# A change to a kernel

A Trainium2 kernel in raw Bass. Each change is traced through the code before it is run; then its result is given, and at the end why.

## The inputs

From the reference program:

~~~python
kernel_name = 'mk_gnn_ffn_d4_gnn_r8_067c78'
~~~

The reference program's inputs, by name, type and shape:

~~~text
x: float32 [1250, 512]
src: int32 [40000]
dst: int32 [40000]
L0_gnn_W_l: float32 [512, 512]
L0_gnn_W_r: float32 [512, 512]
L0_gnn_b: float32 [512]
L0_ffn_Wg: float32 [512, 8]
L0_ffn_bg: float32 [8]
L0_ffn_W1: float32 [8, 512, 256]
L0_ffn_b1: float32 [8, 256]
L0_ffn_W2: float32 [8, 256, 512]
L0_ffn_b2: float32 [8, 512]
L0_ffn_Ws1: float32 [512, 256]
L0_ffn_bs1: float32 [256]
L0_ffn_Ws2: float32 [256, 512]
L0_ffn_bs2: float32 [512]
L1_gnn_alpha: float32 []
L1_gnn_W: float32 [512, 512]
L1_gnn_b: float32 [512]
L1_ffn_gate_w: float32 [1, 512, 8]
L1_ffn_experts: float32 [8, 512, 512]
L2_gnn_W_qkv: float32 [1536, 512]
L2_gnn_b_qkv: float32 [1536]
L2_gnn_W_ff: float32 [512, 512]
L2_gnn_b_ff: float32 [512]
L2_ffn_gfc1_w: float32 [512, 512]
L2_ffn_gfc1_b: float32 [512]
L2_ffn_gfc2_w: float32 [8, 512]
L2_ffn_gfc2_b: float32 [8]
L2_ffn_W1: float32 [256, 512]
L2_ffn_b1: float32 [256]
L2_ffn_W2: float32 [512, 256]
L2_ffn_b2: float32 [512]
L2_ffn_ln_g: float32 [512]
L2_ffn_ln_b: float32 [512]
L2_ffn_tv_W1: float32 [8, 256, 512]
L2_ffn_tv_b1: float32 [8, 256]
L2_ffn_tv_W2: float32 [8, 512, 256]
L2_ffn_tv_b2: float32 [8, 512]
L2_ffn_tv_ln_g: float32 [8, 512]
L2_ffn_tv_ln_b: float32 [8, 512]
L3_gnn_wc: float32 [512, 512]
L3_gnn_wn: float32 [512, 512]
L3_gnn_bias: float32 [512]
L3_ffn_router_w: float32 [512, 8]
L3_ffn_router_b: float32 [8]
L3_ffn_gate_up_proj: float32 [8, 512, 2048]
L3_ffn_gate_up_proj_bias: float32 [8, 2048]
L3_ffn_down_proj: float32 [8, 1024, 512]
L3_ffn_down_proj_bias: float32 [8, 512]
~~~

## The kernel

This version passes the check below. Parts that the changes do not touch are left out, as marked.

~~~python
import numpy as np
import concourse.bass as bass
from concourse import mybir
from concourse.alu_op_type import AluOpType as ALU
from contextlib import ExitStack
F32, F16, I32 = mybir.dt.float32, mybir.dt.float16, mybir.dt.int32
ACT = mybir.ActivationFunctionType
AX = mybir.AxisListType
N, D, E = 1250, 512, 8
P, NT = 125, 10
KD = D // 128
EDGES = 40000
# ... lines 13 to 15 left out
class Kernel:
    def __init__(self, nc, dram):
        self.nc, self.d, self.ctx = nc, dram, ExitStack()
        self.layer_sems = None
    def sb(self, name, shape, dt=F32, ctx=None):
        return (ctx or self.ctx).enter_context(self.nc.sbuf_tensor(name, shape, dt))
    def ps(self, name, shape, ctx):
        return ctx.enter_context(self.nc.psum_tensor(name, shape, F32))
    def sem(self, name):
        if self.layer_sems is None:
            return self.ctx.enter_context(self.nc.semaphore(name))
        self.layer_sems.append(self.nc.alloc_semaphore(name))
        return self.layer_sems[-1]
# ... lines 29 to 35 left out
def build_adjacency(k):
    nc, d = k.nc, k.d
    with ExitStack() as ctx:
# ... lines 39 to 44 left out
        iota = k.sb("iota", [P, N], F16, ctx)
# ... lines 46 to 65 left out
        def _(pool):
            nc.gpsimd.memset(k.ident[:], 0.0)
            pool.drain()
            nc.gpsimd.affine_select(out=k.ident[:], in_=k.ident[:], compare_op=ALU.not_equal, fill=1.0, base=0,
                                    pattern=[[-1, 128]], channel_multiplier=1).then_inc(ident_ok, 1)
            nc.gpsimd.memset(one[:], 1.0).then_inc(iota_ok, 1)
            nc.gpsimd.iota(iota[:], pattern=[[1, N]], base=0, channel_multiplier=0,
                           allow_small_or_imprecise_dtypes=True).then_inc(iota_ok, 1)
# ... lines 74 to 112 left out
        def _(pe):
# ... lines 114 to 128 left out
            with pe.Fori(0, G // 2) as gg:
                for u in range(2):
# ... lines 131 to 133 left out
                    with pe.Fori(first, end) as t:
                        i = pe.snap(item, min_val=0, max_val=G * NT)
                        half = pe.snap(i % 2)
# ... lines 137 to 150 left out
        def _(dve):
# ... lines 152 to 169 left out
            dve.sem_inc(acc_free, 2)
            dve.sem_inc(acc_ok, 4)
            dve.sem_inc(group_done, 1)
# ... lines 173 to 183 left out
            with dve.Fori(0, G // 2) as gg:
                for u in range(2):
# ... lines 186 to 190 left out
                    with dve.Fori(first, end) as t:
                        i = dve.snap(item, min_val=0, max_val=G * NT)
                        half = dve.snap(i % 2)
                        dve.wait_ge(acc_ok, i + 5)
                        nc.vector.tensor_tensor(k.adj[:, bass.ds(t, 1), :], k.adj[:, bass.ds(t, 1), :],
                                                acc[:, bass.ds(half, 1), 0:N], ALU.add).then_inc(acc_free, 1)
                        dve.reg_add(item, item, 1)
                        dve.drain()
def tile_cols(t):
    return slice(t * P, (t + 1) * P)
class Norm:
    def __init__(self, k, name, ctx):
# ... lines 203 to 208 left out
        self.var_ok, self.std_ok, self.y_ok, self.yT_ps, self.yT_ok = k.norm_sems
        self.layer, self.base = k.norms, k.norms * NT
        k.norms += 1
    def vector(self, dve):
# ... lines 213 to 223 left out
        with dve.Fori(0, NT) as t:
            nc.vector.tensor_scalar(k.y[:, bass.ds(t, 1), :], k.x[:, bass.ds(t, 1), :],
                                    self.mean_var[:, bass.ds(t, 1), 0], self.rstd[:, bass.ds(t, 1), 0],
                                    ALU.subtract, ALU.mult).then_inc(self.y_ok, 1)
        dve.drain()
    def scalar(self, act):
# ... lines 230 to 232 left out
        for t in range(NT):
            act.wait_ge(self.yT_ps, self.base + t + 1)
            nc.scalar.copy(k.yT[:, :, tile_cols(t)],
                           k.bank[:, 6 + t % 2, 0:KD * P].rearrange("p (f n) -> p f n", f=KD)).then_inc(self.yT_ok, 1)
    def tensor(self, pe):
        nc, k = self.k.nc, self.k
        for t in range(NT):
            pe.wait_ge(self.y_ok, self.base + t + 1)
            if t >= 2:
                pe.wait_ge(self.yT_ok, self.base + t - 1)
# ... lines 243 to 246 left out
def graph_layer(k, name, kind):
    nc, d = k.nc, k.d
    first = kind == "sage"
    with ExitStack() as ctx:
        norm = Norm(k, name, ctx)
# ... lines 252 to 258 left out
        w_in, adjT_ps, adjT_ok, z_ps, z_ok, own_ps, own_ok, pre_ok, sum_ps, h_ok, gate_ok, done = k.graph_sems
        base, own_base, w_base = k.graphs * NT, k.graphs_own * NT, k.graphs * 48
# ... lines 261 to 268 left out
        def _(sp):
            if kind == "sum":
                sp.dma_start(k.adj[:], k.adj_saved).then_inc(k.adj_in, 16)
            sp.dma_start(w_agg[:], d[weights[0]].rearrange("(f p) n -> p f n", p=128)).then_inc(w_in, 16)
            if w_self is not None:
                sp.dma_start(w_self[:], d[weights[1]].rearrange("(f p) n -> p f n", p=128)).then_inc(w_in, 16)
            else:
                sp.dma_start(alpha[:], d["L1_gnn_alpha"].partition_broadcast(P)).then_inc(w_in, 16)
            sp.dma_start(bias[:], d[weights[2]].partition_broadcast(P)).then_inc(w_in, 16)
        @block.tensor
        def _(pe):
# ... lines 280 to 289 left out
            pe.wait_ge(w_in, w_base + 48)
            if first:
                pe.wait_ge(adjT_ok, NT)
            for t in range(NT):
                pe.wait_ge(norm.yT_ok, norm.base + t + 1)
                if t >= 2:
                    pe.wait_ge(z_ok, base + t - 1)
# ... lines 297 to 300 left out
            for t in range(NT):
# ... lines 302 to 308 left out
                pe.wait_ge(z_ok, base + NT)
                if kind == "sum" and t == 0:
                    pe.wait_ge(k.adj_in, 16)
                if t >= 2:
                    pe.wait_ge(h_ok, base + t - 1)
# ... lines 314 to 318 left out
        def _(act):
            if first:
                for s in range(NT):
# ... lines 322 to 325 left out
                    nc.scalar.copy(k.adjT[:, s, 8 * P:N], k.bank[0:P, b + 2, 0:2 * P]).then_inc(adjT_ok, 1)
            norm.scalar(act)
            for t in range(NT):
                act.wait_ge(z_ps, base + t + 1)
                nc.scalar.copy(k.z[0:P, t, :], k.bank[0:P, t % 2, :]).then_inc(z_ok, 1)
            for t in range(NT):
                if w_self is not None:
# ... lines 333 to 335 left out
                    nc.scalar.copy(own[:, t % 2, :], k.bank[0:P, 4 + t % 2, :]).then_inc(own_ok, 1)
# ... lines 337 to 340 left out
        def _(dve):
# ... lines 342 to 344 left out
            dve.wait_ge(w_in, w_base + 48)
# ... lines 346 to 356 left out
            for t in range(NT):
                dve.wait_ge(sum_ps, base + t + 1)
                if w_self is not None:
                    dve.wait_ge(own_ok, own_base + t + 1)
                    nc.vector.scalar_tensor_tensor(out=h[:], in0=k.bank[0:P, 2 + t % 2, :], scalar=scale[:, t, :],
                                                   in1=own[:, t % 2, :], op0=ALU.mult, op1=ALU.add).then_inc(h_ok, 1)
                    dve.wait_ge(h_ok, base + t + 1)
# ... lines 364 to 369 left out
                else:
                    nc.vector.scalar_tensor_tensor(out=h[:], in0=k.bank[0:P, 2 + t % 2, :], scalar=scale[:, t, :],
                                                   in1=bias[:], op0=ALU.mult, op1=ALU.add).then_inc(h_ok, 1)
                    dve.wait_ge(h_ok, base + t + 1)
# ... lines 374 to 377 left out
                dve.wait_ge(done, base + t + 1)
class Router:
    def __init__(self, k, name, w_gate, b_gate, ctx, extra=0):
# ... lines 381 to 386 left out
        self.share = k.sb(f"{name}_share", [P, NT, E + extra], F32, ctx)
# ... lines 388 to 390 left out
        self.above, self.equal = (spare[:, i * table:(i + 1) * table].rearrange("p (t e o) -> p t e o", t=NT, e=E)
                                  for i in range(2))
# ... lines 393 to 396 left out
        self.turn = k.routers
# ... lines 398 to 401 left out
    def gpsimd(self, pool):
# ... lines 403 to 405 left out
        nc.gpsimd.affine_select(out=self.earlier[:], in_=self.earlier[:], compare_op=ALU.is_gt, fill=0.0, base=0,
                                pattern=[[1, E], [-1, E]], channel_multiplier=0).then_inc(self.earlier_ok, 1)
    def tensor_logits(self, pe, norm):
        nc, k = self.k.nc, self.k
        pe.wait_ge(self.gate_in, 32 * self.turn + 32)
        pe.wait_ge(norm.yT_ok, norm.base + NT)
# ... lines 412 to 416 left out
    def scalar_exp(self, act):
        act.wait_ge(self.shift_ok, self.turn + 1)
        self.k.nc.scalar.activation(self.logit[:], self.logit[:], ACT.Exp).then_inc(self.exp_ok, 1)
    def vector(self, dve, chosen_ok=None):
        nc, k, wide = self.k.nc, self.k, [P, NT, E, E]
        dve.wait_ge(self.logit_ps, self.turn + 1)
        dve.wait_ge(self.gate_in, 32 * self.turn + 32)
        dve.wait_ge(self.earlier_ok, self.turn + 1)
# ... lines 425 to 434 left out
        nc.vector.tensor_tensor(self.logit[:], self.logit[:], self.best[:].unsqueeze(2).broadcast_to([P, NT, E]),
                                ALU.subtract).then_inc(self.shift_ok, 1)
# ... lines 437 to 443 left out
        dve.wait_ge(self.exp_ok, self.turn + 1)
# ... lines 445 to 456 left out
        dve.sem_inc(self.share_ok, 1)
    def tensor_shares(self, pe):
        nc, k = self.k.nc, self.k
        pe.wait_ge(self.share_ok, self.turn + 1)
# ... lines 461 to 464 left out
    def scalar_shares(self, act):
        nc, k = self.k.nc, self.k
        act.wait_ge(self.shareT_ps, self.turn + 1)
        nc.scalar.copy(self.shareT[:, 0:8 * P].rearrange("p (b n) -> p b n", b=2), k.bank[0:E + self.extra, 4:6, 0:4 * P])
        nc.scalar.copy(self.shareT[:, 8 * P:N], k.bank[0:E + self.extra, 6, 0:2 * P]).then_inc(self.shareT_ok, 1)
TOKENS = [(0, 417), (417, 417), (834, N - 834)]
def routed_layer(k, name, kind):
# ... lines 472 to 475 left out
    with ExitStack() as ctx:
        norm = Norm(k, name, ctx)
# ... lines 478 to 485 left out
        if gated:
# ... lines 487 to 490 left out
            half = k.sb(f"{name}_half", [128, 2, 417], F32, ctx)
        else:
            hT = k.z[:].rearrange("p t d -> p (t d)")[:, 0:FH * N].rearrange("p (f n) -> p f n", f=FH)
        w1_in = [k.sem(f"{name}_w1_in{u}") for u in range(2)]
        w2_in = [k.sem(f"{name}_w2_in{u}") for u in range(2)]
        b_in, first_done = k.sem(f"{name}_b_in"), k.sem(f"{name}_first_done")
        first_ps, hidden_ok = k.sem(f"{name}_first_ps"), k.sem(f"{name}_hidden_ok")
        out_ps, out_used, bias_ok, sig_ok = (k.sem(f"{name}_{s}") for s in ("out_ps", "out_used", "bias_ok", "sig_ok"))
        added = k.sem(f"{name}_added")
# ... lines 500 to 505 left out
        def _(sp):
# ... lines 507 to 513 left out
            for e in range(2):
                sp.dma_start(w1[:, e], src1[:, e]).then_inc(w1_in[e], 16)
                if e == 0:
                    sp.dma_start(b1[:, 0:E], d["L3_ffn_gate_up_proj_bias_P" if gated else "L0_ffn_b1_P"]).then_inc(b_in, 16)
                    sp.dma_start(b2[0:E], d["L3_ffn_down_proj_bias" if gated else "L0_ffn_b2"]).then_inc(b_in, 16)
                    if not gated:
                        sp.dma_start(b1[:, E:E + 1], d["L0_ffn_bs1_P"]).then_inc(b_in, 16)
                        sp.dma_start(b2[E:E + 1], d["L0_ffn_bs2"].unsqueeze(0)).then_inc(b_in, 16)
                sp.dma_start(w2[:, e], src2[:, e]).then_inc(w2_in[e], 16)
            with sp.Fori(1, E // 2) as h:
                for u in range(2):
# ... lines 525 to 527 left out
                    sp.wait_ge(out_ps, (e - 1) * NT)
                    sp.dma_start(w2[:, u:u + 1], src2[:, bass.ds(e, 1)]).then_inc(w2_in[u], 16)
            if not gated:
                sp.wait_ge(first_done, E - 1)
                sp.dma_start(w1[:, 0], view1(d["L0_ffn_Ws1"])).then_inc(w1_in[0], 16)
                sp.wait_ge(out_ps, (E - 1) * NT)
# ... lines 534 to 538 left out
        def _(pe):
            norm.tensor(pe)
            router.tensor_logits(pe, norm)
            def expert(e, turn, u):
                pe.wait_ge(w1_in[u], turn * 16 + 16)
                for n in range(STEPS):
                    f, (c0, cn) = n // 3, TOKENS[n % 3]
                    pe.wait_ge(hidden_ok, e * STEPS + n + 1)
                    for part in range(2 if gated else 1):
                        b = n % RING1 * (2 if gated else 1) + part
                        for kk in range(KD):
                            col = (part * FH + f) * 128
                            last = nc.tensor.matmul(k.bank[:, b, 0:cn], w1[:, u, kk, col:col + 128],
                                                    k.yT[:, kk, c0:c0 + cn], start=(kk == 0), stop=(kk == KD - 1))
                    last.then_inc(first_ps, 1)
                pe.wait_ge(hidden_ok, (e + 1) * STEPS + RING1)
                pe.wait_ge(w2_in[u], turn * 16 + 16)
                pe.sem_inc(first_done, 1)
                for t in range(NT):
                    pe.wait_ge(out_used, e * NT + t + 1)
                    for f in range(FH):
                        last = nc.tensor.matmul(k.bank[0:P, 4 + (t + 2 * u) % 4, :],
                                                hT[:, f, tile_cols(t)], w2[:, u, f, :],
                                                start=(f == 0), stop=(f == FH - 1))
                    last.then_inc(out_ps, 1)
            with pe.Fori(0, E // 2) as h:
                for u in range(2):
                    expert(h * 2 + u, h, u)
            if not gated:
                expert(E, E // 2, 0)
            pe.wait_ge(out_used, RING2 + (E + extra) * NT)
            router.tensor_shares(pe)
            pe.wait_ge(router.shareT_ok, router.turn + 1)
            pe.wait_ge(b_in, 32 if gated else 64)
            for t in range(NT):
                if t >= 2:
                    pe.wait_ge(added, t - 1)
                nc.tensor.matmul(k.bank[0:P, t % 2, :], router.shareT[:, tile_cols(t)], b2[:],
                                 start=True, stop=True).then_inc(out_ps, 1)
        @block.scalar
        def _(act):
            norm.scalar(act)
# ... lines 581 to 584 left out
            def expert(e, u):
                act.drain()
                bias = b1_gate if gated else b1
                nc.scalar.copy(b1_now[:, u:u + 1, 0:FH], bias[:, bass.ds(e, 1), :])
                act.drain()
                for n in range(STEPS):
                    f, (c0, cn) = n // 3, TOKENS[n % 3]
                    act.wait_ge(first_ps, e * STEPS + n + 1)
                    if gated:
                        nc.scalar.activation(sig[:, n % 2, 0:cn], k.bank[:, n % 2 * 2, 0:cn], ACT.Sigmoid,
                                             bias=b1_now[:, u, f:f + 1], scale=1.702).then_inc(sig_ok, 1)
                    else:
                        nc.scalar.activation(hT[:, f, c0:c0 + cn], k.bank[:, n % 3, 0:cn], ACT.Relu,
                                             bias=b1_now[:, u, f:f + 1]).then_inc(hidden_ok, 1)
            with act.Fori(0, E // 2) as h:
                for u in range(2):
                    expert(h * 2 + u, u)
            if not gated:
                expert(E, 0)
            router.scalar_shares(act)
        @block.vector
        def _(dve):
            norm.vector(dve)
            router.vector(dve)
            if gated:
                dve.wait_ge(b_in, 32)
                nc.vector.tensor_scalar(b1_gate[:], b1[:, :, 0:FH], 1.702, None, ALU.mult)
                nc.vector.tensor_scalar(b1_up[:], b1[:, :, FH:FIN], 1.0, None, ALU.add)
                dve.drain()
                dve.sem_inc(bias_ok, 1)
            dve.sem_inc(hidden_ok, RING1)
            dve.sem_inc(out_used, RING2)
            def expert(e, u):
                if gated:
                    for n in range(STEPS):
                        f, (c0, cn) = n // 3, TOKENS[n % 3]
                        dve.wait_ge(sig_ok, e * STEPS + n + 1)
                        nc.vector.scalar_tensor_tensor(out=half[:, n % 2, 0:cn], in0=k.bank[:, n % 2 * 2, 0:cn],
                                                       scalar=b1[:, bass.ds(e, 1), f], in1=sig[:, n % 2, 0:cn],
                                                       op0=ALU.add, op1=ALU.mult)
                        dve.drain()
                        nc.vector.scalar_tensor_tensor(out=hT[:, f, c0:c0 + cn], in0=k.bank[:, n % 2 * 2 + 1, 0:cn],
                                                       scalar=b1_up[:, bass.ds(e, 1), f], in1=half[:, n % 2, 0:cn],
                                                       op0=ALU.add, op1=ALU.mult).then_inc(hidden_ok, 1)
                dve.drain()
                for t in range(NT):
                    dve.wait_ge(out_ps, e * NT + t + 1)
                    nc.vector.scalar_tensor_tensor(out=k.x[:, t, :], in0=k.bank[0:P, 4 + (t + 2 * u) % 4, :],
                                                   scalar=router.share[:, t, bass.ds(e, 1)], in1=k.x[:, t, :],
                                                   op0=ALU.mult, op1=ALU.add).then_inc(out_used, 1)
            with dve.Fori(0, E // 2) as h:
                for u in range(2):
                    expert(h * 2 + u, u)
            if not gated:
                expert(E, 0)
            dve.drain()
            for t in range(NT):
# ... lines 642 to 647 stand in the diff
        norm = Norm(k, name, ctx)
        w_gate = k.sb(f"{name}_w_gate", [128, KD, E], F32, ctx)
        ones = k.sb(f"{name}_ones", [P, P], F32, ctx)
# ... lines 651 to 689 stand in the diff
            pe.wait_ge(gate_in, 16)
            pe.wait_ge(norm.yT_ok, norm.base + NT)
            for t in range(NT):
                for f in range(KD):
                    last = nc.tensor.matmul(k.bank[0:P, 5, t * E:(t + 1) * E], k.yT[:, f, tile_cols(t)], w_gate[:, f, :],
                                            start=(f == 0), stop=(f == KD - 1))
            last.then_inc(gate_ps, 1)
            pe.wait_ge(ones_ok, 1)
            with pe.Fori(0, SINKHORN) as i:
                pe.wait_ge(scaled, i + 1)
                nc.tensor.matmul(k.bank[0:P, 4, 0:NT * E], ones[:], gate[:].rearrange("p t e -> p (t e)"),
                                 start=True, stop=True).then_inc(col_ps, 1)
            pe.wait_ge(scaled, SINKHORN + 1)
            for t in range(NT):
                last = nc.tensor.transpose(k.bank[0:E, t // 4, (t % 4) * P:(t % 4 + 1) * P], gate[:, t, :],
                                           k.ident[0:P, 0:P])
            last.then_inc(gateT_ps, 1)
            pe.wait_ge(taken_ok, 1)
# ... lines 708 to 724 stand in the diff
            dve.wait_ge(gate_ps, 1)
            nc.vector.tensor_scalar(gate[:], k.bank[0:P, 5, 0:NT * E].rearrange("p (t e) -> p t e", t=NT), 1e-10, None,
                                    ALU.max).then_inc(scaled, 1)
            with dve.Fori(0, SINKHORN) as i:
                dve.wait_ge(col_ps, i + 1)
                nc.vector.tensor_reduce(col[:], k.bank[0:P, 4, 0:NT * E].rearrange("p (t e) -> p e t", t=NT), AX.X, ALU.add)
                dve.drain()
                nc.vector.reciprocal(col[:], col[:])
                dve.drain()
                nc.vector.tensor_tensor(gate[:], gate[:], col[:].unsqueeze(1).broadcast_to([P, NT, E]), ALU.mult)
                dve.drain()
                nc.vector.tensor_reduce(row[:], gate[:], AX.X, ALU.add)
                dve.drain()
                nc.vector.reciprocal(row[:], row[:])
                dve.drain()
                nc.vector.tensor_tensor(gate[:], gate[:], row[:].unsqueeze(2).broadcast_to([P, NT, E]),
                                        ALU.mult).then_inc(scaled, 1)
            dve.wait_ge(gateT_ps, 1)
            for c0, b, cn in ((0, 0, 4 * P), (4 * P, 1, 4 * P), (8 * P, 2, 2 * P)):
                nc.vector.tensor_copy(gateT[:, c0:c0 + cn], k.bank[0:E, b, 0:cn])
                nc.vector.tensor_copy(left[:, c0:c0 + cn], k.bank[0:E, b, 0:cn])
            dve.drain()
            with dve.Fori(0, (TOP - 1) // 8) as i:
                nc.vector.max(top[:], left[:])
                dve.drain()
                nc.vector.match_replace(left[:], top[:], left[:], -1.0)
                dve.drain()
            nc.vector.max(top[:], left[:])
            dve.drain()
            least = top[:, (TOP - 1) % 8:(TOP - 1) % 8 + 1]
            nc.vector.tensor_scalar(equal[:], gateT[:], least, None, ALU.is_equal)
            nc.vector.tensor_scalar(left[:], gateT[:], least, None, ALU.is_gt)
            dve.drain()
            nc.vector.tensor_reduce(above[:, 0:1], left[:], AX.X, ALU.add)
            dve.wait_ge(ones_ok, 1)
            nc.vector.tensor_tensor_scan(count[:], equal[:], zeros[:], 0.0, ALU.add, ALU.add)
            dve.drain()
            nc.vector.tensor_scalar(above[:, 1:2], above[:, 0:1], -1.0, float(TOP), ALU.mult, ALU.add)
            dve.drain()
# ... lines 764 to 772 stand in the diff
            dve.drain()
            nc.vector.tensor_scalar(row[:], row[:], 1.0, None, ALU.add)
            nc.vector.tensor_tensor(share[:], share[:], taken[:], ALU.mult)
            dve.drain()
# ... lines 777 to 793 stand in the diff
def attention_layer(k, name):
    nc, d = k.nc, k.d
    PAIRS, STEPS = HEADS // 2, 2 * NT
    with ExitStack() as ctx:
        norm = Norm(k, name, ctx)
        qT = k.sb(f"{name}_qT", [128, PAIRS, N], F32, ctx)
        kT = k.sb(f"{name}_kT", [128, PAIRS, N], F32, ctx)
        v = k.sb(f"{name}_v", [P, NT, D], F32, ctx)
        work = k.sb(f"{name}_work", [128, KD * 3 * D], F32, ctx)
        w_qkv = work[:].rearrange("p (f n) -> p f n", f=KD)
        prob = work[0:P, 0:2 * N].rearrange("p (b n) -> p b n", b=2)
        probT = work[0:P, 2 * N:4 * N].rearrange("p (b s n) -> p b s n", b=2, s=NT)
        w_ff = qT[:].rearrange("p h n -> p (h n)")[:, 0:KD * D].rearrange("p (f n) -> p f n", f=KD)
        q_now = k.sb(f"{name}_q_now", [128, 2, N], F32, ctx)
        b_v = k.sb(f"{name}_b_v", [P, D], F32, ctx)
        b_ff = k.sb(f"{name}_b_ff", [P, D], F32, ctx)
        b_qk = k.sb(f"{name}_b_qk", [128, 12], F32, ctx)
        low = k.sb(f"{name}_low", [P, 2, 3], F32, ctx)
        den_now = k.sb(f"{name}_den_now", [P, 4, 1], F32, ctx)
        den = k.sb(f"{name}_den", [P, HEADS, NT], F32, ctx)
        msg = k.y
        spare = k.y[:].rearrange("p t d -> p (t d)")
        w_in, b_in, spilled, b_ok = (k.sem(f"{name}_{s}") for s in ("w_in", "b_in", "spilled", "b_ok"))
        floor_ok, ln_ok, mask_ok = (k.sem(f"{name}_{s}") for s in ("floor_ok", "ln_ok", "mask_ok"))
        qk_ps, qk_ok, v_ps, v_ok = (k.sem(f"{name}_{s}") for s in ("qk_ps", "qk_ok", "v_ps", "v_ok"))
        q_ok, score_ps, part_ok, prob_ok = (k.sem(f"{name}_{s}") for s in ("q_ok", "score_ps", "part_ok", "prob_ok"))
        probT_ps, probT_a, probT_v = (k.sem(f"{name}_{s}") for s in ("probT_ps", "probT_a", "probT_v"))
        pv_ps, pv_ok, msg_ok, msgT_ps, msgT_ok, ff_in, ff_ps, ff_ok = (
            k.sem(f"{name}_{s}") for s in ("pv_ps", "pv_ok", "msg_ok", "msgT_ps", "msgT_ok", "ff_in", "ff_ps", "ff_ok"))
        seen = k.sem(f"{name}_seen")
        block = ctx.enter_context(nc.Block())
        @block.sync
        def _(sp):
            sp.dma_start(k.adj_saved, k.adj[:]).then_inc(spilled, 16)
            sp.dma_start(w_qkv, d["L2_gnn_W_qkv_T"].rearrange("(f p) n -> p f n", p=128)).then_inc(w_in, 16)
            sp.dma_start(b_qk[:], d["L2_gnn_b_qkv_P"].rearrange("p a f -> p (a f)")).then_inc(b_in, 16)
            sp.dma_start(b_v[:], d["L2_gnn_b_qkv"][2 * D:3 * D].partition_broadcast(P)).then_inc(b_in, 16)
# ... lines 831 to 834 left out
        def _(pool):
# ... lines 836 to 838 left out
            for u in range(2):
                rows = slice(DH * u, DH * (u + 1))
                nc.gpsimd.tensor_copy(q_now[rows, u, :], qT[rows, 0, :]).then_inc(q_ok, 1)
            with pool.Fori(1, PAIRS) as pair:
                for u in range(2):
                    rows = slice(DH * u, DH * (u + 1))
                    pool.drain()
                    pool.wait_ge(score_ps, (pair * STEPS - NT + NT * u) * 3)
                    pool.sem_inc(seen, 1)
                    nc.gpsimd.tensor_copy(q_now[rows, u, :], qT[rows, bass.ds(pair, 1), :]).then_inc(q_ok, 1)
        @block.tensor
        def _(pe):
            norm.tensor(pe)
            pe.wait_ge(w_in, 16)
            pe.wait_ge(norm.yT_ok, norm.base + NT)
            for n in range(24):
# ... lines 855 to 857 left out
                for f in range(KD):
                    last = nc.tensor.matmul(k.bank[:, n % 3, 0:cn], w_qkv[:, f, n // 3 * 128:(n // 3 + 1) * 128],
                                            k.yT[:, f, c0:c0 + cn], start=(f == 0), stop=(f == KD - 1))
                last.then_inc(qk_ps, 1)
            for t in range(NT):
                if t >= 2:
                    pe.wait_ge(v_ok, t - 1)
                for f in range(KD):
                    last = nc.tensor.matmul(k.bank[0:P, 3 + t % 2, :], k.yT[:, f, tile_cols(t)], w_qkv[:, f, 2 * D:3 * D],
# ... lines 867 to 870 left out
            def scores(pair, n):
                if n % NT == 0:
                    pe.wait_ge(q_ok, pair * 2 + n // NT + 1)
                for c, (c0, cn) in enumerate(TOKENS):
                    i = 3 * n + c
                    pe.wait_ge(part_ok, pair * STEPS * 3 + i + 1)
                    nc.tensor.matmul(k.bank[0:P, i % SCORE_RING, 0:cn], q_now[:, n // NT, tile_cols(n % NT)],
# ... lines 878 to 893 left out
            def values(pair, n):
# ... lines 895 to 960 left out
        def _(dve):
            norm.vector(dve)
            dve.wait_ge(b_in, 48)
            nc.vector.tensor_scalar(b_qk[:, 0:PAIRS], b_qk[:, 0:PAIRS], -DH ** -0.5, None, ALU.mult).then_inc(b_ok, 1)
            dve.wait_ge(spilled, 16)
            dve.wait_ge(norm.yT_ps, norm.base + NT)
# ... lines 967 to 969 left out
            def values(t):
# ... lines 971 to 986 left out
            dve.sem_inc(part_ok, SCORE_RING)
            dve.sem_inc(pv_ok, 1)
            def minima(pair, n):
                for c, (c0, cn) in enumerate(TOKENS):
                    i = 3 * n + c
                    dve.wait_ge(score_ps, pair * STEPS * 3 + i + 1)
                    dve.sem_inc(seen, 1)
# ... lines 994 to 998 left out
                    dve.sem_inc(part_ok, 1)
# ... lines 1000 to 1004 left out
            def sums(pair, n):
# ... lines 1006 to 1022 left out
            for t in range(NT):
                row = msg[:, t, :].rearrange("p (h c) -> p h c", h=HEADS)
                nc.vector.tensor_tensor(row, row, den[:, :, t:t + 1].broadcast_to([P, HEADS, DH]),
                                        ALU.mult).then_inc(msg_ok, 1)
# ... lines 1027 to 1033 left out
def merged_layer(k, name):
    nc, d = k.nc, k.d
    TABLE = KD * F2
    with ExitStack() as ctx:
        norm = Norm(k, name, ctx)
# ... lines 1039 to 1049 left out
        rows = k.sb(f"{name}_rows", [E + 1, 3, D], F32, ctx)
# ... lines 1051 to 1063 left out
        w_in, small_in, tv_in = k.sem(f"{name}_w_in"), k.sem(f"{name}_small_in"), [k.sem(f"{name}_tv_in{u}") for u in range(2)]
        coef_ok, gate_ps, gate_ok, mean_ok, g_ps, g_ok = (
            k.sem(f"{name}_{s}") for s in ("coef_ok", "gate_ps", "gate_ok", "mean_ok", "g_ps", "g_ok"))
        merged, coef8_ok, w1_ok, w2_ok, norm_ps = (
            k.sem(f"{name}_{s}") for s in ("merged", "coef8_ok", "w1_ok", "w2_ok", "norm_ps"))
        h_ps, h_ok, out_ps, out_used, var_ok, std_ok = (
            k.sem(f"{name}_{s}") for s in ("h_ps", "h_ok", "out_ps", "out_used", "res_var_ok", "res_std_ok"))
# ... lines 1071 to 1074 left out
        def _(sp):
            sp.dma_start(w_g1[:], d["L2_ffn_gfc1_w_T"].rearrange("(f p) n -> p f n", p=128)).then_inc(w_in, 16)
            sp.dma_start(w_g2[:], d["L2_ffn_gfc2_w_T"].rearrange("(f p) n -> p f n", p=128)).then_inc(w_in, 16)
            sp.dma_start(w1[:], d["L2_ffn_W1_T"].rearrange("(f p) n -> p f n", p=128)).then_inc(w_in, 16)
            sp.dma_start(w2[:], d["L2_ffn_W2_T"].rearrange("(f p) n -> p f n", p=128)).then_inc(w_in, 16)
            sp.dma_start(b_g1[:], d["L2_ffn_gfc1_b_P"].rearrange("p a f -> p (a f)")).then_inc(small_in, 16)
            sp.dma_start(b_g2[:], d["L2_ffn_gfc2_b"].partition_broadcast(128)).then_inc(small_in, 16)
            sp.dma_start(b_g2_col[:], d["L2_ffn_gfc2_b"].unsqueeze(1)).then_inc(small_in, 16)
            sp.dma_start(b1[:], d["L2_ffn_b1_P"].rearrange("p a f -> p (a f)")).then_inc(small_in, 16)
            sp.dma_start(tv_b1[:], d["L2_ffn_tv_b1_P"]).then_inc(small_in, 16)
            for i, (tables, shared) in enumerate((("tv_b2", "b2"), ("tv_ln_g", "ln_g"), ("tv_ln_b", "ln_b"))):
                sp.dma_start(rows[0:E, i, :], d[f"L2_ffn_{tables}"]).then_inc(small_in, 16)
                sp.dma_start(rows[E:E + 1, i, :], d[f"L2_ffn_{shared}"].unsqueeze(0)).then_inc(small_in, 16)
# ... lines 1088 to 1100 left out
        def _(pe):
# ... lines 1102 to 1107 left out
            pe.wait_ge(w_in, 64)
            pe.wait_ge(norm.yT_ok, norm.base + NT)
# ... lines 1110 to 1135 left out
            for t in range(NT):
                if t >= 4:
                    pe.wait_ge(out_used, t - 3)
# ... lines 1139 to 1142 left out
                last.then_inc(out_ps, 1)
        @block.scalar
        def _(act):
# ... lines 1146 to 1155 left out
            act.sem_inc(gate_ok, 1)
# ... lines 1157 to 1165 left out
        def _(dve):
# ... lines 1167 to 1174 left out
            nc.vector.tensor_copy(mean_wide[:], mean_h[:].unsqueeze(2).broadcast_to([128, KD, 128])).then_inc(mean_ok, 1)
# ... lines 1176 to 1180 left out
            dve.wait_ge(w_in, 64)
            for e in range(E):
                dve.wait_ge(tv_in[e % 2], 32 * (e // 2 + 1))
                nc.vector.scalar_tensor_tensor(out=w1[:], in0=tv1[:, e % 2], scalar=g[:, e:e + 1], in1=w1[:],
                                               op0=ALU.mult, op1=ALU.add).then_inc(merged, 1)
                nc.vector.scalar_tensor_tensor(out=b1[:], in0=tv_b1[:, e, :], scalar=g[:, e:e + 1], in1=b1[:],
                                               op0=ALU.mult, op1=ALU.add)
                if e == E - 1:
                    dve.drain()
                    dve.sem_inc(w1_ok, 1)
                nc.vector.scalar_tensor_tensor(out=w2[:], in0=tv2[:, e % 2], scalar=g[:, e:e + 1], in1=w2[:],
                                               op0=ALU.mult, op1=ALU.add).then_inc(merged, 1)
                dve.drain()
            dve.sem_inc(w2_ok, 1)
            for t in range(NT):
                dve.wait_ge(out_ps, t + 1)
                nc.vector.tensor_tensor(res[:, t, :], k.y[:, t, :], k.bank[0:P, 4 + t % 4, :], ALU.add).then_inc(out_used, 1)
                dve.wait_ge(out_used, t + 1)
# ... lines 1199 to 1215 left out
SLOTS = 128
ITEMS = (2 * N + E * (SLOTS - 1)) // SLOTS
class Dispatch:
    def __init__(self, k, name, ctx):
        self.k = k
        wide = [P, NT, E]
        self.before = k.sb(f"{name}_before", [P, P], F32, ctx)
# ... lines 1223 to 1233 left out
        self.rows = k.sb(f"{name}_list_rows", [ITEMS + 2, SLOTS, 2], F32, ctx)
        self.nodes = k.sb(f"{name}_nodes", [SLOTS, ITEMS + 2], I32, ctx)
        self.shares = k.sb(f"{name}_shares", [SLOTS, ITEMS + 2], F32, ctx)
        (self.const_ok, self.chosen_ok, self.count_ps, self.slots_ok, self.cleared, self.listed, self.list_in,
         self.list_ps, self.list_ok) = (
            k.sem(f"{name}_{s}") for s in ("const_ok", "chosen_ok", "count_ps", "slots_ok", "cleared", "listed",
                                           "list_in", "list_ps", "list_ok"))
    def gpsimd_constants(self, pool):
# ... lines 1242 to 1246 left out
        nc.gpsimd.affine_select(out=self.before[:], in_=self.before[:], compare_op=ALU.is_gt, fill=0.0, base=0,
                                pattern=[[1, P]], channel_multiplier=-1)
        nc.gpsimd.iota(self.rows[:, :, 0], pattern=[[1, SLOTS]], base=N, channel_multiplier=0,
                       allow_small_or_imprecise_dtypes=True)
        for kth in range(2):
            nc.gpsimd.iota(self.pair[:, kth, :, 0], pattern=[[P, NT]], base=0, channel_multiplier=1,
                           allow_small_or_imprecise_dtypes=True)
        pool.drain()
        pool.sem_inc(self.const_ok, 1)
        nc.gpsimd.dma_start(k.slot_list.rearrange("(i s) a -> i s a", s=SLOTS), self.rows[:]).then_inc(self.cleared, 16)
    def gpsimd_list(self, pool):
# ... lines 1258 to 1266 left out
        nc.gpsimd.dma_start(self.rows[:], k.slot_list.rearrange("(i s) a -> i s a", s=SLOTS)).then_inc(self.list_in, 16)
# ... lines 1268 to 1274 left out
    def tensor_list(self, pe):
# ... lines 1276 to 1280 left out
        last.then_inc(self.list_ps, 1)
    def vector_slots(self, dve, chosen, share, earlier, scratch):
# ... lines 1283 to 1323 left out
        dve.sem_inc(self.slots_ok, 1)
    def vector_list(self, dve):
        nc, k = self.k.nc, self.k
        dve.wait_ge(self.list_ps, 1)
# ... lines 1328 to 1331 left out
    def range(self, eng, e):
        first = eng.value_load(self.first_item[0:1, bass.ds(e, 1)], min_val=0, max_val=ITEMS - 1)
        end = eng.value_load(self.first_item[0:1, bass.ds(e + 1, 1)], min_val=1, max_val=ITEMS)
        return first, end
def top_two_layer(k, name):
# ... lines 1337 to 1339 left out
    with ExitStack() as ctx:
        norm = Norm(k, name, ctx)
# ... lines 1342 to 1347 left out
        rows = k.sb(f"{name}_rows", [SLOTS, D], F32, ctx)
        rowsT = k.sb(f"{name}_rowsT", [128, KD, SLOTS], F32, ctx)
# ... lines 1350 to 1356 left out
        y_out, spare_out, x_out, w_in, b_in, b2_in, out_done = (
            k.sem(f"{name}_{s}") for s in ("y_out", "spare_out", "x_out", "w_in", "b_in", "b2_in", "out_done"))
        rows_in, rows_ps, rowsT_ok, seen, items_done = (
            k.sem(f"{name}_{s}") for s in ("rows_in", "rows_ps", "rowsT_ok", "seen", "items_done"))
        gate_ps, up_ps, gate_ok, sig_ok, hid_ok, hT_ps, hT_ok = (
            k.sem(f"{name}_{s}") for s in ("gate_ps", "up_ps", "gate_ok", "sig_ok", "hid_ok", "hT_ps", "hT_ok"))
        out_ok, out_free, summed, bias_ps, bias_added = (
            k.sem(f"{name}_{s}") for s in ("out_ok", "out_free", "summed", "bias_ps", "bias_added"))
# ... lines 1365 to 1398 left out
        def _(pool):
# ... lines 1400 to 1420 left out
            with pool.Fori(0, E) as e:
                first, end = disp.range(pool, e)
                with pool.Fori(first, end) as i:
# ... lines 1424 to 1432 left out
                    nc.gpsimd.indirect_dma_start(
                        k.sums, bass.IndirectOffsetOnAxis(ap=now_out[:], axis=0), out[:], None,
                        compute_op=ALU.add).then_inc(summed, 16)
# ... lines 1436 to 1441 left out
        def _(pe):
# ... lines 1443 to 1454 left out
            def transpose(bank, parts):
                for f in range(KD):
                    last = nc.tensor.transpose(k.bank[:, bank, f * SLOTS:(f + 1) * SLOTS], parts[:, f * 128:(f + 1) * 128],
                                               k.ident[:])
                return last
# ... lines 1460 to 1462 left out
            def expert(e, u):
                first, end = disp.range(pe, e)
                pe.wait_ge(w_in, e * 32 + 32)
                pe.sem_inc(seen, 1)
                with pe.Fori(first, end) as i:
                    pe.wait_ge(rowsT_ok, i + 1)
                    for b in range(2):
                        for part, done in ((0, gate_ps), (1, up_ps)):
                            for f in range(KD):
                                last = nc.tensor.matmul(k.bank[:, 2 * b + part, :], rowsT[:, f, :],
                                                        w1[:, u, f, part * H + b * 512:part * H + (b + 1) * 512],
                                                        start=(f == 0), stop=(f == KD - 1))
                            last.then_inc(done, 1)
                    pe.wait_ge(hid_ok, i * 2 + 1)
                    transpose(4, hid[:, 0, :]).then_inc(hT_ps, 1)
                    pe.wait_ge(rows_in, i * 16 + 32)
                    transpose(6, rows).then_inc(rows_ps, 1)
                    pe.wait_ge(hT_ok, i * 2 + 1)
                    pe.wait_ge(out_ok, i + 1)
                    for f in range(KD):
                        nc.tensor.matmul(k.bank[:, 7, :], hT[:, f, :], w2[:, u, f, :], start=(f == 0), stop=False)
                        if f == KD - 2:
                            pe.wait_ge(hid_ok, i * 2 + 2)
                            transpose(5, hid[:, 1, :]).then_inc(hT_ps, 1)
                    pe.wait_ge(hT_ok, i * 2 + 2)
                    for f in range(KD, FH):
                        last = nc.tensor.matmul(k.bank[:, 7, :], hT[:, f, :], w2[:, u, f, :], start=False,
                                                stop=(f == FH - 1))
                    last.then_inc(items_done, 1)
# ... lines 1492 to 1517 left out
        def _(dve):
# ... lines 1519 to 1528 left out
            def expert(e, u):
                first, end = disp.range(dve, e)
                dve.wait_ge(b_in, e * 16 + 16)
                dve.sem_inc(seen, 1)
                with dve.Fori(first, end) as i:
                    for b in range(2):
                        dve.wait_ge(gate_ps, i * 2 + b + 1)
                        nc.vector.tensor_tensor(gate[:, b, :], k.bank[:, 2 * b, :], b1[:, u, b * 512:(b + 1) * 512],
                                                ALU.add).then_inc(gate_ok, 1)
                        dve.wait_ge(sig_ok, i * 2 + b + 1)
                        nc.vector.tensor_tensor(gate[:, b, :], gate[:, b, :], sig[:, b, :], ALU.mult)
                        dve.wait_ge(up_ps, i * 2 + b + 1)
                        nc.vector.scalar_tensor_tensor(out=hid[:, b, :], in0=k.bank[:, 2 * b + 1, :], scalar=1.0,
                                                       in1=b1[:, u, H + b * 512:H + (b + 1) * 512],
                                                       op0=ALU.add, op1=ALU.add)
                        dve.drain()
                        nc.vector.tensor_tensor(hid[:, b, :], hid[:, b, :], gate[:, b, :], ALU.mult).then_inc(hid_ok, 1)
                    dve.wait_ge(items_done, i + 1)
                    dve.wait_ge(out_free, i + 1)
                    nc.vector.tensor_scalar(out[:], k.bank[:, 7, :], disp.shares[:, bass.ds(i, 1)], None,
                                            ALU.mult).then_inc(out_ok, 1)
                    dve.drain()
# ... lines 1551 to 1562 left out
def program(nc, dram, stop=8):
    k = Kernel(nc, dram)
    with k.ctx:
        k.x = k.sb("x", [P, NT, D])
        k.ident = k.sb("ident", [128, 128])
# ... lines 1568 to 1570 left out
        k.y_rows = nc.dram_tensor("y_rows", (N + SLOTS, D), F32, kind="Internal").ap()
        k.sums = nc.dram_tensor("sums", (N + SLOTS, D), F32, kind="Internal").ap()
# ... lines 1573 to 1582 left out
        k.yT = k.sb("yT", [128, KD, N])
# ... lines 1584 to 1586 left out
        k.bank = k.ps("bank", [128, 8, 512], k.ctx)
# ... lines 1588 to 1616 left out
def laid_out(inputs):
# ... lines 1618 to 1622 left out
    for n in ('L0_ffn_b1', 'L0_ffn_bs1', 'L2_gnn_b_qkv', 'L2_ffn_gfc1_b', 'L2_ffn_b1', 'L2_ffn_tv_b1'):
        b = np.asarray(inputs[n])
        rows = b.reshape(-1, b.shape[-1] // 128, 128)
# ... lines 1626 to 1638 left out
~~~

## The check

Each version is built for the chip and then run in the instruction-level simulator with its race detector on. The run must end, and the outputs must be finite and agree with the reference within bounds. A version can fail by a data race, a semaphore race, a deadlock, NaN or inf, wrong values, a read of memory that it has not written, or a refusal by the build. The simulator fills memory that was never written with NaN and refuses most reads of bytes that still belong to an earlier tile. The race detector takes semaphore waits and drains, with what follows from them, as order. Queue order serves between TensorE's matmuls and transposes, except in the row-tile case below; on another engine it does not order a compute instruction's write after an earlier compute instruction's read, whatever the distance. It also counts as data races, when nothing orders them, two engines on one PSUM bank and 32-partition quadrant, reads included; two matmuls from different row tiles of one tiling mode into one bank and quadrant; and two Pool instructions in which different Q7 cores both read or both write the same 16 partitions, the cores being counted from each operand's start partition. A wait on an engine's compute instruction covers its earlier compute instructions. Most reads of SBUF or PSUM bytes last written under another tensor's name are refused, padding included.

## Change 1, to the kernel above

~~~diff
--- before.py
+++ after.py
@@ -642,6 +642,7 @@
                 dve.wait_ge(out_ps, (E + extra) * NT + t + 1)
                 nc.vector.tensor_tensor(k.x[:, t, :], k.x[:, t, :], k.bank[0:P, t % 2, :], ALU.add).then_inc(added, 1)
 SINKHORN, TOP = 8, N // E
+HALF = TOP // 2
 def balanced_layer(k, name):
     nc, d = k.nc, k.d
     with ExitStack() as ctx:
@@ -651,39 +652,74 @@
         gate = k.sb(f"{name}_gate", [P, NT, E], F32, ctx)
         col = k.sb(f"{name}_col", [P, E], F32, ctx)
         row = k.sb(f"{name}_row", [P, NT], F32, ctx)
-        gateT = k.sb(f"{name}_gateT", [E, N], F32, ctx)
-        left = k.sb(f"{name}_left", [E, N], F32, ctx)
         top = k.sb(f"{name}_top", [E, 8], F32, ctx)
         zeros = k.sb(f"{name}_zeros", [E, N], F32, ctx)
-        equal = k.sb(f"{name}_equal", [E, N], F32, ctx)
-        count = k.sb(f"{name}_count", [E, N], F32, ctx)
+        gateT, left, equal, count = (k.yT[0:E, i, :] for i in range(4))
+        y_flat, yT_flat = k.y[:].rearrange("p t d -> p (t d)"), k.yT[:].rearrange("p f n -> p (f n)")
+        hot = [(y_flat[:, e * NT * HALF:(e + 1) * NT * HALF] if e < 6 else
+                yT_flat[0:P, (e - 4) * NT * HALF:(e - 3) * NT * HALF]).rearrange("p (t s) -> p t s", t=NT)
+               for e in range(E)]
+        rows = [k.y[0:HALF, i, :] if i < NT else yT_flat[0:HALF, (i - NT) * D:(i - NT + 1) * D] for i in range(2 * E)]
         above = k.sb(f"{name}_above", [E, 2], F32, ctx)
         taken = k.sb(f"{name}_taken", [P, NT, E], F32, ctx)
         share = k.sb(f"{name}_share", [P, NT, E], F32, ctx)
-        w = k.sb(f"{name}_w", [128, 2, KD, D], F32, ctx)
+        w = k.sb(f"{name}_w", [128, E, KD, D], F32, ctx)
+        iota = k.sb(f"{name}_iota", [P, HALF], F32, ctx)
+        node_id = k.sb(f"{name}_node_id", [P, NT], F32, ctx)
+        place = k.sb(f"{name}_place", [P, NT, E], F32, ctx)
+        values = k.sb(f"{name}_values", [P, NT, E, 4], F32, ctx)
+        nodes = k.sb(f"{name}_nodes", [HALF, 2 * E], I32, ctx)
+        shares = k.sb(f"{name}_shares", [HALF, 2 * E], F32, ctx)
+        rowsT = k.sb(f"{name}_rowsT", [128, 2, KD, HALF], F32, ctx)
+        out = k.sb(f"{name}_out", [HALF, 2, D], F32, ctx)
         gate_in, gate_ps, scaled = k.sem(f"{name}_gate_in"), k.sem(f"{name}_gate_ps"), k.sem(f"{name}_scaled")
         col_ps, gateT_ps, taken_ok = k.sem(f"{name}_col_ps"), k.sem(f"{name}_gateT_ps"), k.sem(f"{name}_taken_ok")
-        taken_ps, out_ps, out_used = k.sem(f"{name}_taken_ps"), k.sem(f"{name}_out_ps"), k.sem(f"{name}_out_used")
-        ones_ok, w_in = k.sem(f"{name}_ones_ok"), [k.sem(f"{name}_w_in{u}") for u in range(2)]
+        taken_ps, ones_ok, w_in = (k.sem(f"{name}_{s}") for s in ("taken_ps", "ones_ok", "w_in"))
+        y_out, x_out, hot_ok, list_ps, list_ok = (k.sem(f"{name}_{s}") for s in ("y_out", "x_out", "hot_ok", "list_ps", "list_ok"))
+        rows_in, rows_ps, rowsT_ok, out_ps, out_ok, summed, x_back = (
+            k.sem(f"{name}_{s}") for s in ("rows_in", "rows_ps", "rowsT_ok", "out_ps", "out_ok", "summed", "x_back"))
         block = ctx.enter_context(nc.Block())
         src = d["L1_ffn_experts"].rearrange("e (f p) n -> p e f n", p=128)
         @block.sync
         def _(sp):
             sp.dma_start(w_gate[:], d["L1_ffn_gate_w"].rearrange("h (f p) e -> p (h f) e", p=128)).then_inc(gate_in, 16)
-            for e in range(2):
-                sp.dma_start(w[:, e], src[:, e]).then_inc(w_in[e], 16)
-            with sp.Fori(1, E // 2) as h:
-                for u in range(2):
-                    e = h * 2 + u
-                    sp.wait_ge(out_ps, (e - 1) * NT)
-                    sp.dma_start(w[:, u:u + 1], src[:, bass.ds(e, 1)]).then_inc(w_in[u], 16)
+            sp.dma_start(w[:], src).then_inc(w_in, 16)
+            sp.dma_start(k.sums[0:N].rearrange("(t p) d -> p t d", p=P), k.x[:]).then_inc(x_out, 16)
+            sp.wait_ge(norm.y_ok, norm.base + NT)
+            sp.dma_start(k.y_rows[0:N].rearrange("(t p) d -> p t d", p=P), k.y[:]).then_inc(y_out, 16)
+            sp.wait_ge(x_out, 16)
+            sp.wait_ge(summed, 2 * E * 16)
+            sp.dma_start(k.x[:], k.sums[0:N].rearrange("(t p) d -> p t d", p=P)).then_inc(x_back, 16)
+            sp.wait_ge(x_back, 16)
         @block.gpsimd
         def _(pool):
             nc.gpsimd.memset(ones[:], 1.0)
+            nc.gpsimd.iota(iota[:], pattern=[[1, HALF]], base=1, channel_multiplier=0,
+                           allow_small_or_imprecise_dtypes=True)
+            nc.gpsimd.iota(node_id[:], pattern=[[P, NT]], base=0, channel_multiplier=1,
+                           allow_small_or_imprecise_dtypes=True)
             nc.gpsimd.memset(zeros[:], 0.0).then_inc(ones_ok, 1)
+            pool.wait_ge(y_out, 16)
+            pool.wait_ge(list_ok, 1)
+            for i in range(2 * E):
+                nc.gpsimd.indirect_dma_start(rows[i], None, k.y_rows,
+                                             bass.IndirectOffsetOnAxis(ap=nodes[:, i:i + 1], axis=0)).then_inc(rows_in, 16)
+            pool.wait_ge(x_out, 16)
+            for i in range(2 * E):
+                if i and i % 2 == 0:
+                    pool.wait_ge(summed, i * 16)
+                pool.wait_ge(out_ok, i + 1)
+                nc.gpsimd.indirect_dma_start(k.sums, bass.IndirectOffsetOnAxis(ap=nodes[:, i:i + 1], axis=0),
+                                             out[:, i % 2, :], None, compute_op=ALU.add).then_inc(summed, 16)
         @block.scalar
         def _(act):
             norm.scalar(act)
+            for i in range(2 * E):
+                act.wait_ge(rows_ps, i + 1)
+                if i >= 2:
+                    act.wait_ge(out_ps, i - 1)
+                nc.scalar.copy(rowsT[:, i % 2, :, :],
+                               k.bank[:, i % 2, 0:KD * HALF].rearrange("p (f n) -> p f n", f=KD)).then_inc(rowsT_ok, 1)
         @block.tensor
         def _(pe):
             norm.tensor(pe)
@@ -708,17 +744,32 @@
             for t in range(NT):
                 last = nc.tensor.transpose(k.bank[0:P, 4, t * E:(t + 1) * E], gateT[:, tile_cols(t)], k.ident[0:E, 0:E])
             last.then_inc(taken_ps, 1)
-            def expert(e, turn, u):
-                pe.wait_ge(w_in[u], turn * 16 + 16)
+            for e in range(E):
+                pe.wait_ge(hot_ok, e + 1)
                 for t in range(NT):
-                    pe.wait_ge(out_used, e * NT + t + 1)
-                    for f in range(KD):
-                        last = nc.tensor.matmul(k.bank[0:P, (t + 2 * u) % 4, :], k.yT[:, f, tile_cols(t)], w[:, u, f, :],
-                                                start=(f == 0), stop=(f == KD - 1))
-                    last.then_inc(out_ps, 1)
-            with pe.Fori(0, E // 2) as h:
-                for u in range(2):
-                    expert(h * 2 + u, h, u)
+                    last = nc.tensor.matmul(k.bank[0:HALF, 5, e * 4:(e + 1) * 4], hot[e][:, t, :], values[:, t, e, :],
+                                            start=(t == 0), stop=(t == NT - 1))
+            last.then_inc(list_ps, 1)
+            def transpose_rows(i):
+                pe.wait_ge(rows_in, (i + 1) * 16)
+                if i >= 2:
+                    pe.wait_ge(rowsT_ok, i - 1)
+                for f in range(KD):
+                    last = nc.tensor.transpose(k.bank[:, i % 2, f * HALF:(f + 1) * HALF], rows[i][:, f * 128:(f + 1) * 128],
+                                               k.ident[0:HALF, 0:HALF])
+                last.then_inc(rows_ps, 1)
+            transpose_rows(0)
+            pe.wait_ge(w_in, 16)
+            for i in range(2 * E):
+                if i + 1 < 2 * E:
+                    transpose_rows(i + 1)
+                pe.wait_ge(rowsT_ok, i + 1)
+                if i >= 2:
+                    pe.wait_ge(out_ok, i - 1)
+                for f in range(KD):
+                    last = nc.tensor.matmul(k.bank[0:HALF, 2 + i % 2, :], rowsT[:, i % 2, f, :], w[:, i // 2, f, :],
+                                            start=(f == 0), stop=(f == KD - 1))
+                last.then_inc(out_ps, 1)
         @block.vector
         def _(dve):
             norm.vector(dve)
@@ -764,9 +815,15 @@
             nc.vector.scalar_tensor_tensor(out=count[:], in0=count[:], scalar=above[:, 1:2], in1=equal[:],
                                            op0=ALU.is_le, op1=ALU.mult)
             dve.drain()
-            nc.vector.tensor_tensor(gateT[:], count[:], left[:], ALU.add).then_inc(taken_ok, 1)
+            nc.vector.tensor_tensor(gateT[:], count[:], left[:], ALU.add)
+            dve.drain()
+            nc.vector.tensor_tensor_scan(count[:], gateT[:], zeros[:], 0.0, ALU.add, ALU.add)
+            dve.drain()
+            nc.vector.tensor_tensor(gateT[:], gateT[:], count[:], ALU.mult).then_inc(taken_ok, 1)
             dve.wait_ge(taken_ps, 1)
-            nc.vector.tensor_copy(taken[:], k.bank[0:P, 4, 0:NT * E].rearrange("p (t e) -> p t e", t=NT))
+            nc.vector.tensor_copy(place[:], k.bank[0:P, 4, 0:NT * E].rearrange("p (t e) -> p t e", t=NT))
+            dve.drain()
+            nc.vector.tensor_scalar(taken[:], place[:], 0.0, None, ALU.is_gt)
             dve.drain()
             nc.vector.tensor_reduce(row[:], taken[:], AX.X, ALU.add)
             nc.vector.tensor_scalar(share[:], gate[:], 0.5, None, ALU.is_gt)
@@ -777,17 +834,35 @@
             nc.vector.reciprocal(row[:], row[:])
             dve.drain()
             nc.vector.tensor_tensor(share[:], share[:], row[:].unsqueeze(2).broadcast_to([P, NT, E]), ALU.mult)
-            dve.sem_inc(out_used, 4)
-            def expert(e, u):
-                dve.drain()
-                for t in range(NT):
-                    dve.wait_ge(out_ps, e * NT + t + 1)
-                    nc.vector.scalar_tensor_tensor(out=k.x[:, t, :], in0=k.bank[0:P, (t + 2 * u) % 4, :],
-                                                   scalar=share[:, t, bass.ds(e, 1)], in1=k.x[:, t, :],
-                                                   op0=ALU.mult, op1=ALU.add).then_inc(out_used, 1)
-            with dve.Fori(0, E // 2) as h:
-                for u in range(2):
-                    expert(h * 2 + u, u)
+            nc.vector.tensor_scalar(values[:, :, :, 1], place[:], float(HALF), None, ALU.is_gt)
+            dve.drain()
+            nc.vector.tensor_tensor(values[:, :, :, 0], taken[:], values[:, :, :, 1], ALU.subtract)
+            nc.vector.scalar_tensor_tensor(out=place[:], in0=values[:, :, :, 1], scalar=float(-HALF), in1=place[:],
+                                           op0=ALU.mult, op1=ALU.add)
+            dve.wait_ge(y_out, 16)
+            dve.drain()
+            for half in range(2):
+                nc.vector.tensor_tensor(values[:, :, :, 2 + half], values[:, :, :, half], share[:], ALU.mult)
+            dve.drain()
+            for half in range(2):
+                nc.vector.tensor_tensor(values[:, :, :, half], values[:, :, :, half],
+                                        node_id[:].unsqueeze(2).broadcast_to([P, NT, E]), ALU.mult)
+            dve.drain()
+            for e in range(E):
+                nc.vector.tensor_tensor(hot[e], place[:, :, e:e + 1].broadcast_to([P, NT, HALF]),
+                                        iota[:].unsqueeze(1).broadcast_to([P, NT, HALF]), ALU.is_equal).then_inc(hot_ok, 1)
+            dve.wait_ge(list_ps, 1)
+            lists = k.bank[0:HALF, 5, 0:4 * E].rearrange("s (e c h) -> s e c h", e=E, c=2)
+            nc.vector.tensor_copy(nodes[:].rearrange("s (e h) -> s e h", e=E), lists[:, :, 0, :])
+            nc.vector.tensor_copy(shares[:].rearrange("s (e h) -> s e h", e=E), lists[:, :, 1, :])
+            dve.drain()
+            dve.sem_inc(list_ok, 1)
+            for i in range(2 * E):
+                dve.wait_ge(out_ps, i + 1)
+                if i >= 2:
+                    dve.wait_ge(summed, (i - 1) * 16)
+                nc.vector.tensor_scalar(out[:, i % 2, :], k.bank[0:HALF, 2 + i % 2, :], shares[:, i:i + 1], None,
+                                        ALU.mult).then_inc(out_ok, 1)
 HEADS, DH = 8, 64
 SCORE_RING = 5
 PIECES = [(0, 4), (4, 7), (7, 10)]
~~~

### Trace

**1. Hunks in order.**
- New constant: TOP = 1250 // 8 = 156, so HALF = 78.
- Buffers: `gateT, left, equal, count` become planes of `k.yT[0:8]`. `hot` and `rows` are views of `k.y` and `k.yT`. `w` grows to all 8 experts. `iota, node_id, place, values, nodes, shares, rowsT, out` are new.
- Semaphores: `y_out, x_out, hot_ok, list_ps, list_ok, rows_in, rows_ps, rowsT_ok, out_ok, summed, x_back` are new. `out_used` goes, and `w_in` becomes a single semaphore.
- sync: one weight load, x to `k.sums`, y to `k.y_rows`, and finally sums back to x.
- gpsimd: two iotas, 16 gathers on `rows_in`, 16 accumulating scatters on `summed`.
- scalar: 16 copies from banks 0/1 to `rowsT`.
- tensor: list matmuls into bank 5, row transposes into banks 0/1, expert matmuls into banks 2/3.
- vector: ranks, one-hots, lists, and scaling into `out`.

**2. Space.** `w` goes from 16384 to 65536 bytes per partition (+49152). The four removed tables give back 4 × 5000 = 20000. The rest adds 312+40+320+1280+64+64+2496+4096 = 8672. Net growth is about 37.8 KB. The global allocations are left out, so no total can be formed. The printed locals here come to about 82 KB, while the attention layer's `qT, kT, v, work, q_now` alone come to about 95 KB. Nothing printed shows an overflow.

**3. Do the yT planes overwrite live data?** The gate matmuls read all of `k.yT`. `dve.wait_ge(gate_ps, 1)` follows the last of them, and `gateT` is written only later, after `gateT_ps`. The tensor name is unchanged, so the foreign-name rule is not met. Closed.

**4. Do the hot views collide?** hot[0..5] fill y columns 0..4680 of 5120. hot[6] is yT 1560..2340 and hot[7] is 2340..3120. These cover `left` (1250..2500) and part of `equal` (2500..3750), whose readers are earlier vector instructions followed by drains. The PE reads `gateT` at 0..1250, outside both views, and `taken_ps` is awaited anyway. The y DMA reads `k.y`; `dve.wait_ge(y_out, 16)` precedes the first hot write. The PE transposes of y come before `gate_ps`. Closed.

**5. Do the gathers overwrite hot too early?** rows[0..9] are y planes; rows[10..15] are yT 0..3072. The Pool waits for `list_ok`, which follows `list_ps`, raised by the last list matmul. PE completes in order, so every hot read is finished. `pool.wait_ge(y_out, 16)` covers the DRAM rows. Every list slot is filled, since each expert takes 156 nodes, so indices stay in 0..1249.

**6. List arithmetic.** The scan gives places 1..156. `values[...,1]` is place > 78, and `values[...,0]` is taken minus it. Places above 78 lose 78, and `iota` starts at 1. Channels 2 and 3 hold the shares, computed before channels 0 and 1 are multiplied by node ids, with a drain between. The view "(e c h)" reads c=0 as nodes and c=1 as shares. `node_id` and `iota` precede the memset carrying `ones_ok`, which the vector engine awaits. Consistent.

**7. PSUM ring.** Transpose i into bank i%2 waits for `rowsT_ok` i−1, the copy of i−2. Copy i waits for `out_ps` i−1, so matmul i−2 has read its `rowsT` slot. Matmul i into bank 2+i%2 waits for `out_ok` i−1. For i=2 the values are 1, 1, 1; for i=15 they are 14, 14, 14. Bank 5 is rewritten only after `hot_ok`, which the vector engine raises after its last earlier read of it. Ordered.

**8. Can `rows_in` be met by the wrong gather?** The Pool loop issues 16 gathers, each `.then_inc(rows_in, 16)`, with no wait between them. The PE does `pe.wait_ge(rows_in, (i + 1) * 16)` per item. For i=0 the wait is for 16, while up to sixteen DMAs can be in flight on that semaphore. Gather 1 could supply part of the 16 before gather 0 has landed, or several could supply parts. At i=7 the threshold is 128, which later gathers may help fill. Only i=15, at 256, means every gather is complete. The Trainium skill's DMA page states that two DMAs in flight sharing one semaphore let such a wait pass before the earlier one lands, and that DMAs through one queue are not ordered in completion. No line closes this: the wait is met by different increments, and the read of rows[0] is not ordered after its write.

**9. Is `summed` alike?** The Pool waits only at even i, so scatters 0 and 1 are both in flight. The vector engine at i=2 waits for `summed` ≥ 16 and then overwrites `out[:, 0, :]`, which scatter 0 reads. Scatter 1 can supply part of the 16. At i=4 the threshold is 48, with scatters 2 and 3 outstanding: the same fault. The odd cases (i=3 waits for 32) are whole totals. The pair's destination rows are disjoint, since both belong to one expert's list.

**10. Other waits.** `x_out`, `y_out`, `x_back` and `w_in` have one DMA each. The final `summed` wait of 256 is a full total. For deadlock: scatter 0 needs `out_ok` 1, `out` 2 needs scatter increments, and the Pool at i=2 needs 32 from scatters already issued. No cycle.

**11. Weighing.** The first fault met is the `rows_in` wait of step 8, with `summed` of step 9 after it. Both exist on every schedule that lets two gathers or scatters overlap, and nothing prevents that. An unordered data access follows from the same cause, but the wait itself is ambiguous, so a semaphore race is the expected report. The remaining doubt is whether the detector treats one Pool queue's DMAs as completing in order.

Verdict before the run: it fails with a semaphore race (chance of passing: 13 in 100).

### Result

The version failed with a semaphore race.

~~~text
SemaphoreRace: PE (I-3407) waits for semaphore $157 l1_ffn_rows_in >= 16, which can be met by Pool (I-2994) (incremented it to 16) and also by Pool (I-3039) (incremented it to 256): on hardware the wait may pass after either.
~~~

## Trying a fix

Step 8 found it: PE (I-3407) is the wait of item 0, I-2994 gather 0, and I-3039, at 256, the sixteenth of the unordered gathers. Each gather gets its own semaphore, which keeps them all in flight. Step 9's `summed` slip needs scatter i to wait for scatter i−1.

~~~diff
--- before.py
+++ after.py
@@ -677,6 +677,7 @@
         taken_ps, ones_ok, w_in = (k.sem(f"{name}_{s}") for s in ("taken_ps", "ones_ok", "w_in"))
         y_out, x_out, hot_ok, list_ps, list_ok = (k.sem(f"{name}_{s}") for s in ("y_out", "x_out", "hot_ok", "list_ps", "list_ok"))
-        rows_in, rows_ps, rowsT_ok, out_ps, out_ok, summed, x_back = (
-            k.sem(f"{name}_{s}") for s in ("rows_in", "rows_ps", "rowsT_ok", "out_ps", "out_ok", "summed", "x_back"))
+        rows_in = [k.sem(f"{name}_rows_in{i}") for i in range(2 * E)]
+        rows_ps, rowsT_ok, out_ps, out_ok, summed, x_back = (
+            k.sem(f"{name}_{s}") for s in ("rows_ps", "rowsT_ok", "out_ps", "out_ok", "summed", "x_back"))
         block = ctx.enter_context(nc.Block())
         src = d["L1_ffn_experts"].rearrange("e (f p) n -> p e f n", p=128)
@@ -704,8 +705,8 @@
             for i in range(2 * E):
                 nc.gpsimd.indirect_dma_start(rows[i], None, k.y_rows,
-                                             bass.IndirectOffsetOnAxis(ap=nodes[:, i:i + 1], axis=0)).then_inc(rows_in, 16)
+                                             bass.IndirectOffsetOnAxis(ap=nodes[:, i:i + 1], axis=0)).then_inc(rows_in[i], 16)
             pool.wait_ge(x_out, 16)
             for i in range(2 * E):
-                if i and i % 2 == 0:
+                if i:
                     pool.wait_ge(summed, i * 16)
                 pool.wait_ge(out_ok, i + 1)
@@ -752,5 +753,5 @@
             last.then_inc(list_ps, 1)
             def transpose_rows(i):
-                pe.wait_ge(rows_in, (i + 1) * 16)
+                pe.wait_ge(rows_in[i], 16)
                 if i >= 2:
                     pe.wait_ge(rowsT_ok, i - 1)
~~~

Each `rows_in[i]` has one incrementing DMA, so 16 means that gather i has landed. With `if i:`, scatter i is issued only after `summed` reaches i * 16, so the vector engine's (i - 1) * 16 counts scatters 0 to i - 2 alone. No wait cycle arises: `out_ok` never needs a later scatter. The layer takes 15 more semaphores; $157 suggests room below 256. A data race or wrong value hidden behind the first report remains the main risk. Chance of passing: 82 in 100.

The patched version passed the check.

The run confirms that both mends together pass; neither was run alone, and the patched version was not run on a chip. The `rows_in` part cures the race and keeps all sixteen gathers in flight. The `if i:` part closes step 9's slip too, but gives up the overlap of a pair's two scatters. That is more order than needed: a `summed` semaphore for each `out` slot would have kept the overlap.

## Why change 1 failed

The Trainium skill's DMA page gives the rule: two DMAs in flight on one semaphore can pass a wait before the earlier one has landed, since completion is not first in, first out. A chip would be harmed too: the first transpose could read `rows[0]` before its data lands. Before the change, each `w_in[u]` had one load in flight; the next waited on `out_ps`, raised after the PE had passed its wait.

The trace in hindsight. The forecast before the first run was right, and step 8 decided it. Step 9's second fault is also in the code, but no run reported it separately; in the patched version each scatter waits for the one before. Two slips, neither of consequence: step 2, "about 82 KB", where the printed locals sum to 80,908 bytes; and step 4, where the two views are said to cover `left` (1250..2500), but `hot[6]` starts at 1560, so they cover only part of it. Step 11's open doubt is settled for this wait: in judging it, the detector does not take the Pool queue's gathers as completing in order.

To carry over. When several DMAs raise one semaphore, check for each wait that every increment it does not count is ordered after the wait, or after the increments that it counts; where one is ordered after neither, the count does not say which DMA landed.
